# A change to a kernel

A Trainium2 kernel in raw Bass. Each change is traced through the code before it is run; then its result is given, and at the end why.

## The kernel

This version passes the check below. Parts that the changes do not touch are left out, as marked.

~~~python
from contextlib import ExitStack
import concourse.bass as bass
from concourse import mybir
ALU = mybir.AluOpType
ACT = mybir.ActivationFunctionType
F32 = mybir.dt.float32
F16 = mybir.dt.float16
I32 = mybir.dt.int32
U32 = mybir.dt.uint32
AX = mybir.AxisListType
RMAX = bass.bass_isa.ReduceOp.max
P = 128
# ... lines 13 to 22 left out
    def __init__(self, eng, sem, call, per, start=0):
        self.eng, self.sem, self.per, self.n = eng, sem, per, 0
# ... lines 25 to 40 left out
def cutter(arena):
    off = [0]
    def take(shape, dtype, at=None):
        n = 1
        for s in shape:
            n *= s
        words = n * (2 if dtype == F16 else 4) // 4
        a = off[0] if at is None else at
        if at is None:
            off[0] += words
        assert a + words <= arena.shape[1], (a + words, arena.shape)
        v = arena[:, a:a + words]
        if dtype != F32:
            v = v.bitcast(dtype)
        names = "abcdef"[:len(shape)]
        if len(shape) > 1:
            v = v.rearrange(f"p ({' '.join(names)}) -> p {' '.join(names)}",
                            **{names[i]: shape[i] for i in range(1, len(shape))})
        return v
    return take, off
class ExpertWeights:
    CH = 8
    SK = 6
    def __init__(self, nc, st, arena, at, w1, b1, w2):
        def sem(name):
            return st.enter_context(nc.semaphore(name))
        self.w1, self.b1, self.w2 = w1, b1, w2
        self.E, self.D, self.F = E, D, F = w1.shape
        self.KD, self.KF = D // P, F // P
        take, _ = cutter(arena[:, at:])
        self.w1s = take([2, self.KD * F], F16)
        self.w2s = None
# ... lines 73 to 75 left out
        self.wp2, self.s1, self.s2, self.inv1, self.inv2, self.hb, self.hp2, self.sh = (
            take([1], F32) for _ in range(8))
        self.en = take([E], F32)
# ... lines 79 to 84 left out
    def load(self, sp, e, second):
        D, F, KF = self.D, self.F, self.KF
        for c in range(4):
            if second:
                src = self.w2[bass.ds(e, 1), c * (F // 4):(c + 1) * (F // 4), :]\
                    .rearrange("o (j p) d -> p (o j) d", p=P)
                dst = self.raw.rearrange("p (j d) -> p j d", d=D)[:, c * (KF // 4):(c + 1) * (KF // 4), :]
            else:
                src = self.w1[bass.ds(e, 1), c * P:(c + 1) * P, :].rearrange("o p f -> (o p) f")
# ... lines 94 to 109 left out
    def scales(self, dve, u, second):
# ... lines 111 to 115 left out
        if second:
            s.step(dve.tensor_scalar(self.s2.bitcast(I32), wp2.bitcast(I32), -1, float((254 + TOP) << 23),
                                     ALU.mult, ALU.add))
            s.link(dve.tensor_scalar(self.inv2, wp2, hp2[:, 0:1], 2.0 ** (-2 * TOP), ALU.mult, ALU.mult))
            s.n += 2
            dve.sem_inc(self.s_step, 2)
        else:
            s.step(dve.tensor_scalar(self.s1.bitcast(I32), wp2.bitcast(I32), -1, float((254 + TOP) << 23),
                                     ALU.mult, ALU.add))
            s.link(dve.scalar_tensor_tensor(out=hb, in0=mw, scalar=float(self.D), in1=self.mb, op0=ALU.mult,
                                            op1=ALU.add))
            s.link(dve.tensor_scalar(hp2.bitcast(I32), hb.bitcast(I32), EXPONENT, None, ALU.bitwise_and))
            dve.tensor_scalar(self.inv1, wp2, 2.0 ** -TOP / LN_SCALE, None, ALU.mult)
            s.link(dve.tensor_scalar(self.sh.bitcast(I32), hp2.bitcast(I32), -1, float((254 + TOP) << 23),
                                     ALU.mult, ALU.add))
    def split(self, second):
        return (self.w2s, self.s2) if second else (self.w1s, self.s1)
    def high_part(self, act, u, c, second):
# ... lines 134 to 137 left out
        act.mul(w[:, 0, c * n:(c + 1) * n], self.raw[:, c * n:(c + 1) * n], sc[:, 0:1]).then_inc(self.s_hi, 1)
# ... lines 139 to 145 left out
class MergeOperands:
    def __init__(self, nc, st, arena, at, NB, w_qv, b_qv, g_x, g_f, w_r, b_r, hc):
        def sem(name):
            return st.enter_context(nc.semaphore(name))
        self.w_qv, self.b_qv, self.g_x, self.g_f, self.w_r, self.b_r, self.hc = w_qv, b_qv, g_x, g_f, w_r, b_r, hc
        self.D = D = w_qv.shape[1]
        self.KD = KD = D // P
        self.FT = FT = 3 * KD
        E = w_r.shape[1]
        take, off = cutter(arena)
        self.Wt = take([FT, 2, D], F16)
        late = take([2 * KD, D], F32)
        self.ft, self.x2 = [None] * 2, [None] * 2
        self.ft[0], self.x2[0] = take([3, 2, KD, 256], F16), take([2, D], F32)
# ... lines 160 to 162 left out
        self.ft[1], self.x2[1] = take([3, 2, KD, 256], F16), take([2, D], F32)
# ... lines 164 to 166 left out
        take, _ = cutter(arena[:, at:])
        self.bqb, self.brb = take([D], F32), take([E], F32)
        self.wr, self.wrs = take([KD, E], F32), take([KD, 2, E], F16)
        self.mx = take([5], F32)
        self.u, self.up2, self.sig, self.rp2, self.rsc = (take([1], F32) for _ in range(5))
        self.sc3 = take([3], F32)
        self.cY, self.cR, self.tx, self.tf, self.rw = (take([1], F32) for _ in range(5))
# ... lines 174 to 182 left out
    def load_feats(self, sp, feats, b, v):
        sp.dma_start_transpose(self.ft[v].rearrange("p f s k i -> p (f s k) i"),
                               feats[bass.ds(b * 256, 256)].rearrange("i f s d -> i (f s d)"))\
            .then_inc(self.f_loaded[v], 16)
    def load_x(self, sp, x, b, v):
        sp.dma_start(self.x2[v], x[bass.ds(b * 256, 256), :].rearrange("(q p) d -> p q d", p=P))\
# ... lines 189 to 195 left out
    def load_weights(self, eng, n):
        part = slice(n * self.KD, (n + 1) * self.KD)
        eng.dma_start(self.W[n], self.w_qv.rearrange("(c p) d -> p c d", p=P)[:, part, :])\
           .then_inc(self.w_loaded[n], 16)
    def sum_part(self, act, n):
# ... lines 201 to 204 left out
        act.activation(self.Wt.rearrange("p c s d -> p (c s d)")[:, 0:size],
# ... lines 206 to 215 left out
    def scales(self, dve):
# ... lines 217 to 220 left out
        s.link(dve.scalar_tensor_tensor(out=t1[:, 0:1], in0=mx[:, 3:4], scalar=32.0, in1=mx[:, 0:1],
                                        op0=ALU.mult, op1=ALU.add))
# ... lines 223 to 228 left out
        s.link(dve.tensor_scalar(sig.bitcast(I32), up2.bitcast(I32), -1, float((254 + TOP) << 23),
                                 ALU.mult, ALU.add))
# ... lines 231 to 234 left out
    def router_scale(self, dve):
# ... lines 236 to 241 left out
        s.link(dve.tensor_scalar(rsc.bitcast(I32), rp2.bitcast(I32), -1, float((254 + TOP) << 23),
                                 ALU.mult, ALU.add))
# ... lines 244 to 253 left out
    def fold_part(self, dve, k):
# ... lines 255 to 258 left out
        s.step(dve.scalar_tensor_tensor(out=self.W[0][:, k, :], in0=self.W[3][:, k, :],
                                        scalar=self.hcn[:, k:k + 1], in1=self.W[0][:, k, :], op0=ALU.mult,
                                        op1=ALU.add))
# ... lines 262 to 272 left out
    def high(self, act, n):
        k = self.ORDER[n]
        act.wait_ge(self.prep, self.scaled if k >= self.KD else self.folded)
        act.mul(self.Wt[:, k, 0, :], self.W[k // self.KD][:, k % self.KD, :], self.sc3[:, k // self.KD:k // self.KD + 1]).then_inc(self.w_hi, 1)
    def merge(self, pe, q, out):
        pe.wait_ge(self.f_loaded[0], 16)
        for n, k in enumerate(self.ORDER):
            pe.wait_ge(self.w_lo, n + 1)
            for s, r in ((0, 0), (0, 1), (1, 0)):
                mm = pe.matmul(out[:, q, :], self.ft[0][:, k // self.KD, s, k % self.KD, q * P:(q + 1) * P],
                               self.Wt[:, k, r, :], start=(n + s + r == 0), stop=(n == self.FT - 1 and s == 1))
        mm.then_inc(self.y_done, 1)
    def low(self, dve, n):
        k = self.ORDER[n]
        dve.wait_ge(self.w_hi, n + 1)
        dve.scalar_tensor_tensor(out=self.Wt[:, k, 1, :], in0=self.W[k // self.KD][:, k % self.KD, :],
                                 scalar=self.sc3[:, k // self.KD:k // self.KD + 1],
                                 in1=self.Wt[:, k, 0, :], op0=ALU.mult, op1=ALU.subtract).then_inc(self.w_lo, 1)
def attention(nc, st, ps, arena, cst, x, ctx, w_sim, b_sim, feats, rows, hc_out, mg):
    D = x.shape[1]
    KD = D // P
    NI, J = x.shape[0], ctx.shape[0]
# ... lines 295 to 312 left out
    take, off = cutter(arena)
    ctxT = take([2 * KD, JT * P], F16)
    qT = take([QT, 2 * KD, P], F16)
    assert off[0] == mg.queries
    qh = take([QT, 2, D], F16)
    eh = take([QT, 2, D], F16)
# ... lines 319 to 322 left out
    S = take([2, J + -J % 4], F32)
    assert off[0] >= mg.end
    at = off[0]
    ctxN = take([JT, 2, D], F16)
    raw = take([JT, D], F32, at + 4 * D)
    at = off[0]
    PT = take([LAST, 2 * TC, P], F16)
    junk = take([CW * TC], F16, at + 4 * D)
    PTl = take([3, P], F16)
    stage = take([2, 2, CW], F16)
    stl = take([3, P], F16)
    xs = take([XR, QT, D], F32)
    feat = take([2, 2, 2, D], F16)
    hq, ehs, tmp, acc = (take([D], F32) for _ in range(4))
    blank = take([rows.shape[1]], F32)
    wmx = take([2], F32)
    bound, qp2, qscale, qrow = (take([1], F32) for _ in range(4))
    ew, ewt = take([U], F32), take([QT], F32)
    csum, gp2, gscale, sinv, pscale = (take([NC], F32) for _ in range(5))
    gmax, gms = take([1], F32), take([1], F32)
    vmax, vp2, vinv, hqs = (take([1], F32) for _ in range(4))
# ... lines 344 to 348 left out
    gtop, ngt, f, fw = (take([1], F32) for _ in range(4))
    lneps, warm = take([1], F32), take([1], F32)
    ident, identf, onesf = cst["ident"], cst["identf"], cst["onesf"]
    hc, wtot, cinv_g = hc_out["hc"], hc_out["wtot"], hc_out["ctx_inv"]
    rowbuf = (row0, hq)
    psS = [ps[:, n, :] for n in range(4)]
    psO = [ps[:, 4 + n, :] for n in range(2)]
    psN = [ps[:, 4 + n, 0:NC] for n in range(2)]
    psV = ps[:, 7, 0:P]
    psT = [ps[:, 6 + n, :].bitcast(F16).rearrange("p (k i) -> p k i", i=P) for n in range(2)]
    psQ = ps[:, 3, :].bitcast(F16).rearrange("p (k i) -> p k i", i=P)
    psY_first = ps[:, 2:4, :]
    psX, psH = ps[:, 0, 0:P], ps[:, 1, 0:KD + 1]
    def sem(name):
        return st.enter_context(nc.semaphore(name))
# ... lines 364 to 377 left out
        sem(s) for s in ("qk_done", "scores_ready", "max_done", "m_step", "exp_done", "hi_done", "p_ready",
                         "l_step", "av_done"))
# ... lines 380 to 394 left out
    def xrow(b, q):
        return xs[:, bass.ds(b % XR, 1), q, :].rearrange("p o d -> p (o d)")
    def sync(sp):
        def load_x(b):
# ... lines 399 to 401 left out
            sp.dma_start(xs[:, bass.ds(b % XR, 1)].rearrange("p o q d -> p (o q) d"),
                         x[bass.ds(b * IB, IB), :].rearrange("(q p) d -> p q d", p=P)).then_inc(x_loaded, 16)
# ... lines 404 to 429 left out
        def store_e(b):
            sp.wait_ge(ln_lo, QT * (b + 1))
            apart(sp, sp_passed)
            sp.dma_start(feats[bass.ds(b * IB, IB), 0].rearrange("(q p) s d -> p q (s d)", p=P),
                         eh.rearrange("p q s d -> p q (s d)")).then_inc(e_out, 16)
        def store_f(u, par):
            sp.wait_ge(f_lo, 2 * u + 2)
            apart(sp, sp_passed)
            sp.dma_start(feats[bass.ds(u * P, P), 1:3].rearrange("p f s d -> p (f s d)"),
                         feat[:, par].rearrange("p f s d -> p (f s d)")).then_inc(f_out[par], 16)
        def blank_rows(t, n):
            sp.dma_start(rows.rearrange("(t p) c -> p t c", p=P)[:, bass.ds(t, n), :], bcast(blank, n))\
# ... lines 442 to 519 left out
        with sp.Fori(2, NB - 2) as b:
# ... lines 521 to 528 left out
    def gpsimd(pool):
# ... lines 530 to 540 left out
        pool.iota(blank[:, D:D + 1].bitcast(U32), pattern=[[0, 1]], base=NI, channel_multiplier=0)\
            .then_inc(made, 1)
        mg.reduce_max(pool)
    def vector(dve):
# ... lines 545 to 565 left out
        def norm_weight(b):
            s = Steps(dve, ew_step, b, EK)
            dve.wait_ge(ln_step, LK * (b + 1))
            for q in range(QT):
                if q:
                    s.wait()
                if isinstance(b, int):
                    s.step(dve.tensor_tensor_reduce(out=tmp, in0=xrow(b, q), in1=w1b, scale=1.0, scalar=0.0,
                                                    op0=ALU.mult, op1=ALU.add, accum_out=ewt[:, q:q + 1]))
                else:
                    dve.tensor_tensor(tmp, xrow(b, q), w1b, ALU.mult).then_inc(ew_made, 1)
                    dve.wait_ge(ew_made, QT * (b - 3) + q + 1)
                    s.step(dve.tensor_reduce(ewt[:, q:q + 1], tmp, AX.X, ALU.add))
            s.wait()
            s.step(dve.tensor_scalar(ew[:, bass.ds(b * QT, QT)], ewt, 1 / LN_SCALE, bs[:, 0:1], ALU.mult, ALU.add))
        def query_rows(u, b, q, row, at):
# ... lines 582 to 587 left out
            s.step(dve.scalar_tensor_tensor(out=row, in0=w23b[:, 0, :], scalar=qscale[:, 0:1], in1=row,
                                            op0=ALU.mult, op1=ALU.add))
# ... lines 590 to 592 left out
        def chunk_scale(c):
# ... lines 594 to 596 left out
            s.link(dve.tensor_scalar(p2.bitcast(I32), psN[c % 2][:, c:c + 1].bitcast(I32), 0.5, float(127 << 22),
                                     ALU.mult, ALU.add))
            s.link(dve.tensor_scalar(p2.bitcast(I32), p2.bitcast(I32), EXPONENT, None, ALU.bitwise_and))
            s.step(dve.tensor_scalar(gscale[:, c:c + 1].bitcast(I32), p2.bitcast(I32), -1, float((254 + TOP) << 23),
                                     ALU.mult, ALU.add))
            s.step(dve.tensor_scalar(sinv[:, c:c + 1], p2, qp2[:, 0:1], 2.0 ** (-2 * TOP), ALU.mult, ALU.mult))
        def common_scale():
# ... lines 604 to 606 left out
            s.link(dve.tensor_scalar(gms.bitcast(I32), gmax.bitcast(I32), -1, float((254 + TOP) << 23),
                                     ALU.mult, ALU.add))
# ... lines 609 to 611 left out
        def value_scale():
# ... lines 613 to 615 left out
            s.link(dve.tensor_scalar(vp2.bitcast(I32), vp2.bitcast(I32), 0.5, float(127 << 22), ALU.mult, ALU.add))
            s.link(dve.tensor_scalar(vp2.bitcast(I32), vp2.bitcast(I32), EXPONENT, None, ALU.bitwise_and))
            s.link(dve.tensor_scalar(vinv.bitcast(I32), vp2.bitcast(I32), -1, float(254 << 23), ALU.mult, ALU.add))
# ... lines 619 to 629 left out
        def tail_low():
            low = slice(COPIES[1], COPIES[1] + JR)
# ... lines 632 to 654 left out
        def row_sum(u, par):
            s = Steps(dve, l_step, u, 2)
            dve.wait_ge(exp_done, NC * (u + 1))
            s.link(dve.tensor_reduce(lt, ls[:, par, :], AX.X, ALU.add))
            s.step(dve.reciprocal(R[:, par:par + 1], lt))
        def pool_top(u, b, par):
# ... lines 661 to 664 left out
            s.link(dve.tensor_tensor(tz[:, 1:2], m[:, par:par + 1], ew[:, bass.ds(u, 1)], ALU.add))
            s.link(dve.tensor_tensor(new, tz[:, 0:1], tz[:, 1:2], ALU.max))
            s.step(dve.tensor_scalar(npool, new, -1.0, None, ALU.mult))
        def pool_rows(u, b, q):
# ... lines 669 to 672 left out
            s.step(dve.scalar_tensor_tensor(out=acc, in0=acc, scalar=rw[:, 0:1], in1=tmp, op0=ALU.mult, op1=ALU.add))
            s.step(dve.scalar_tensor_tensor(out=wt, in0=wt, scalar=rw[:, 0:1], in1=rw[:, 1:2], op0=ALU.mult,
                                            op1=ALU.add))
            s.step(dve.tensor_copy(tz[:, 0:1], new))
        def outputs(u, b, q):
# ... lines 678 to 680 left out
            s.link(dve.tensor_scalar(hq, psO[q], R[:, q:q + 1], hqs[:, 0:1], ALU.mult, ALU.mult))
# ... lines 682 to 765 left out
        s.link(dve.scalar_tensor_tensor(out=bound, in0=wmx[:, 1:2], scalar=32.0, in1=wmx[:, 0:1],
                                        op0=ALU.mult, op1=ALU.add))
        s.link(dve.tensor_scalar(bound, bound, TINY, None, ALU.max))
        s.link(dve.tensor_scalar(qp2.bitcast(I32), bound.bitcast(I32), EXPONENT, None, ALU.bitwise_and))
        s.link(dve.tensor_scalar(qscale.bitcast(I32), qp2.bitcast(I32), -1, float((254 + TOP) << 23),
                                 ALU.mult, ALU.add))
# ... lines 772 to 776 left out
        dve.tensor_copy(ident, identf).then_inc(eye, 1)
# ... lines 778 to 844 left out
        with dve.Fori(2, NB - 1) as b:
# ... lines 846 to 857 left out
    def scalar(act):
# ... lines 859 to 888 left out
        def scores(n, bank, par, c, freed=None):
# ... lines 890 to 1012 left out
        with act.Fori(2, NB - 1) as b:
# ... lines 1014 to 1024 left out
    def tensor(pe):
# ... lines 1026 to 1030 left out
        def turn(j):
# ... lines 1032 to 1034 left out
            for s in range(2):
                for k in range(KD):
                    mm = pe.transpose(psT[j % 2][:, s * KD + k, :], ctxN[:, j, s, k * P:(k + 1) * P], ident)
            mm.then_inc(ct_done, 1)
        def turn_query(q, out):
            pe.wait_ge(row_step, 2 * QT + q + 1)
            for s in range(2):
                for k in range(KD):
                    mm = pe.transpose(out[:, s * KD + k, :], qh[:, q, s, k * P:(k + 1) * P], ident)
            mm.then_inc(q0_done, 1)
# ... lines 1045 to 1051 left out
        def scores(bank, q, c):
            a, z = COLS[c]
            out = psS[bank][:, 0:z - a]
            for k in range(KD):
                for s, r in ((0, 0), (0, 1), (1, 0)):
                    mm = pe.matmul(out, qT[:, q, s * KD + k, :], ctxT[:, r * KD + k, a:z],
                                   start=(k == 0 and s + r == 0), stop=(k == KD - 1 and s == 1))
            mm.then_inc(qk_done, 1)
        def products(u, q, c, first=False):
# ... lines 1061 to 1064 left out
            for j in range(a, z):
                if j == JT - 1:
                    mm = pe.matmul(psO[q], PTl[:, 2, :], ctxN[:, j, 0, :], start=False, stop=True)
                    continue
                for s, r in ((0, 0), (0, 1), (1, 0)):
                    turned = PT[:, c, s * TC + j - a, :] if c < LAST else PTl[:, s, :]
                    mm = pe.matmul(psO[q], turned, ctxN[:, j, r, :], start=(j + s + r == 0), stop=False)
            mm.then_inc(av_done, 1)
# ... lines 1073 to 1099 left out
        sums(3)
        turn(2)
        turn_query(0, psQ)
        turn(3)
        sums(4)
        pe.wait_ge(q0_ready, 1)
        for v in range(2):
            pe.wait_ge(ct_out[v], 2)
        first_scores(0, 0)
        first_scores(0, 1)
        sums(5)
        first_scores(0, 2)
        turn_query(1, psT[0])
        sums(6)
        first_scores(0, 3)
        pe.wait_ge(q0_ready, QT)
        first_scores(1, 0)
        first_scores(0, 4)
        first_scores(1, 1)
        first_scores(0, 5)
        first_scores(0, 6)
        first_scores(1, 2)
        first_scores(1, 3)
        pe.wait_ge(common, 4)
        pe.wait_ge(g_step, GK * NC)
        pe.matmul(psV, vmax.broadcast_to([P, P]), identf, start=True, stop=True).then_inc(v_done, 1)
        first_scores(1, 4)
        first_scores(1, 5)
        first_scores(1, 6)
        half(1, 0, first=True)
        half(1, 1, first=True)
        with pe.Fori(2, NB) as b:
            half(b, 0)
            half(b, 1)
        for i in range(2):
            half(NB, i, last=True)
        pe.wait_ge(scores_ready, NC * U)
        for q in range(QT):
            mg.merge(pe, q, psY_first)
        pe.wait_ge(acc_step, 2 * U)
    return sync, gpsimd, vector, scalar, tensor
def merge_and_route(nc, st, ps, arena, cst, x, feats, rows, x1_out, mg, ew):
    D = x.shape[1]
    KD = D // P
    NI = x.shape[0]
    IB = 256
    NB, QT = NI // IB, IB // P
    E = ew.E
    CAP = rows.shape[0] // E
    NS = E * CAP
    FT = mg.FT
    ROW = rows.shape[1]
    MAXES = {4: 0, 5: 1, 6: 2, 7: 3}
    SCALED = 8
# ... lines 1154 to 1159 stand in the diff
    ft, x2 = mg.ft, mg.x2
    xn = take([QT, D], F32)
    row = [take([QT, ROW], F32) for _ in range(NR)]
    halves = [r.bitcast(F16) for r in row]
    xT = take([QT, 2, KD, P], F16)
    stats, mv = take([QT, 6], F32), take([QT, 2], F32)
    sd, rs, shift = take([QT], F32), take([QT], F32), take([QT], F32)
    lneps = take([1], F32)
    iota8, tok = take([E], F32), take([NI // P], U32)
    lg, lgx, ex = take([QT, E], F32), take([QT, E + 2], F32), take([QT, E + 2], F32)
    lsum, lr = take([QT], F32), take([QT], F32)
    g2 = take([QT, 2], F32)
    m8, ix = take([QT, 8], F32), take([QT, 8], U32)
    ixf, ixc = take([2, QT], F32), take([2, QT], F32)
    oh = take([2, QT, E], F32)
    mask = take([QT, E], F16)
    count = take([E], F32)
    base, pos, ohp = take([QT, E], F32), take([QT, E], F32), take([2, QT, E], F32)
    pk, kp, tot, away = (take([2, QT], F32) for _ in range(4))
    dsti = [take([2, QT], U32) for _ in range(NR)]
    wk, wsum, wi = take([QT, 2], F32), take([QT], F32), take([QT], F32)
    tri, ones = take([P], F16), take([P], F16)
    trif = take([P], F32)
    ident = cst["ident"]
    bqb, brb, wrs, cY, cR, tf = mg.bqb, mg.brb, mg.wrs, mg.cY, mg.cR, mg.tf
    psY, psY_first = [ps[:, 0:2, :], ps[:, 6:8, :]], ps[:, 2:4, :]
    psR = [ps[:, n, :].bitcast(F16).rearrange("p (c i) -> p c i", i=P) for n in (2, 5)]
    psG = ps[:, 3, 0:QT * E].rearrange("p (i e) -> p i e", e=E)
    psK = ps[:, 4, 0:2 * QT * E].rearrange("p (n e) -> p n e", e=E)
    psB = ps[:, 4, 0:P]
    def sem(name):
        return st.enter_context(nc.semaphore(name))
    made, start = sem("made2"), sem("start")
    f_loaded, x_loaded = mg.f_loaded, mg.x_loaded
    x_stored = [sem("x1_stored_0"), sem("x1_stored_1")]
    y_done = mg.y_done
    y_step, sd_done, hi_done, turned, xt_ready, logits, e_done, r_step, counted = (sem(s) for s in (
        "y_step", "sd_done", "row_hi", "turned", "xt_ready", "logits", "e_done", "r_step",
        "counted"))
    sent = [sem(f"sent_{r}") for r in range(NR)]
    sp_passed, dve_passed, bias_last = sem("sp_passed_2"), sem("dve_passed_2"), sem("bias_last")
    YQ = [QT + 1, QT + 3]
    YN = QT + 2 * QT + QT
    YK = YN + 2 + 2 * QT
    YL = 7
    YB = YK * (NB - 1)
    def earlier(b):
        return 16 * 2 * QT * (b // NR)
    R1 = 7 + 2 * QT
    RK = R1 + 20 + QT
    RB = RK * (NB - 1)
    RQ1, RQ = 9, 9 + 21
    def sync(sp):
        sp.dma_start(ew.b1n, ew.b1.rearrange("e (f p) -> (e f) p", p=P)).then_inc(ew.b1_loaded, 16)
        def store(b, v, n):
            sp.wait_ge(y_step, YK * b + YQ[1])
            apart(sp, sp_passed)
            sp.dma_start(x1_out[bass.ds(b * IB, IB), :].rearrange("(q p) d -> p q d", p=P), x2[v])\
# ... lines 1218 to 1221 left out
        with sp.Fori(0, NB // 2 - 1) as n:
# ... lines 1223 to 1235 left out
    def gpsimd(pool):
# ... lines 1237 to 1240 left out
        pool.iota(iota8, pattern=[[1, E]], base=0, channel_multiplier=0,
# ... lines 1242 to 1245 left out
        pool.iota(ew.en, pattern=[[1, E]], base=0, channel_multiplier=0,
# ... lines 1247 to 1249 left out
        def scatter(r, q):
            for k in range(2):
                pool.indirect_dma_start(
                    out=rows, out_offset=bass.IndirectOffsetOnAxis(ap=dsti[r][:, k, q:q + 1], axis=0),
                    in_=row[r][:, q, :], in_offset=None, bounds_check=NS - 1, oob_is_err=False)\
# ... lines 1255 to 1266 left out
    def vector(dve):
        def add_bias(b, v, q):
            s = Steps(dve, y_step, b, YK)
            s.n = q
            s.step(dve.tensor_tensor(x2[v][:, q, :], x2[v][:, q, :], bqb, ALU.add))
        def y_part(b, v, q, first=False):
# ... lines 1273 to 1276 left out
            s.link(dve.scalar_tensor_tensor(out=x2[v][:, q, :], in0=(psY_first if first else psY[v])[:, q, :], scalar=cY[:, 0:1],
                                            in1=x2[v][:, q, :], op0=ALU.mult, op1=ALU.add))
# ... lines 1279 to 1297 left out
        def route_1(base, qs, ready):
# ... lines 1299 to 1301 left out
            s.link(dve.scalar_tensor_tensor(out=lg[:, qs], in0=psG[:, qs], scalar=cR[:, 0:1], in1=bcast(brb, n),
                                            op0=ALU.mult, op1=ALU.add))
# ... lines 1304 to 1310 left out
            s.step(dve.tensor_tensor(lgx[:, qs, 0:E], lg[:, qs], spread(m8[:, qs, 0], E), ALU.subtract))
            s.step(dve.tensor_tensor(lgx[:, qs, E:E + 2], m8[:, qs, 0:2], spread(m8[:, qs, 0], 2), ALU.subtract))
            s.wait()
            s.link(dve.tensor_copy(ixf[:, :, qs], ix[:, qs, 0:2].rearrange("p q k -> p k q")))
            for k in range(2):
                s.step(dve.tensor_tensor(oh[:, k, qs], bcast(iota8, n), spread(ixf[:, k, qs], E), ALU.is_equal))
            s.wait()
            s.step(dve.tensor_tensor(mask[:, qs], oh[:, 0, qs], oh[:, 1, qs], ALU.add))
            return s
        def route_2(s, c, qs, b, exps, passed):
# ... lines 1321 to 1325 left out
            s.link(dve.tensor_reduce(lsum[:, qs], ex[:, qs, 0:E], AX.X, ALU.add))
            s.link(dve.reciprocal(lr[:, qs], lsum[:, qs]))
            s.step(dve.tensor_tensor(g2[:, qs], ex[:, qs, E:E + 2], spread(lr[:, qs], 2), ALU.mult))
            s.step(dve.tensor_scalar(ixc[:, :, qs], ixf[:, :, qs], float(CAP), None, ALU.mult))
# ... lines 1330 to 1332 left out
            s.step(dve.tensor_copy(info[:, :, 0:1].bitcast(U32).rearrange("p q o -> p (q o)"), tok[:, c]))
# ... lines 1334 to 1336 left out
            for q in range(first + 1, last + 1):
                s.link(dve.tensor_tensor(base[:, q, :], base[:, q - 1, :], psK[:, QT + q - 1, :], ALU.add))
            s.step(dve.tensor_tensor(count, base[:, last, :], psK[:, QT + last, :], ALU.add))
            s.link(dve.tensor_tensor(pos[:, qs], psK[:, qs], base[:, qs], ALU.add))
# ... lines 1341 to 1343 left out
            s.link(dve.tensor_reduce(pk[:, :, qs], ohp[:, :, qs], AX.X, ALU.add))
            s.step(dve.tensor_scalar(kp[:, :, qs], pk[:, :, qs], float(CAP), None, ALU.is_lt))
            s.step(dve.tensor_scalar(away[:, :, qs], pk[:, :, qs], float(CAP), FAR, ALU.is_ge, ALU.mult))
            s.link(dve.tensor_tensor(tot[:, :, qs], pk[:, :, qs], ixc[:, :, qs], ALU.add))
            s.step(dve.tensor_tensor(wk[:, qs], kp[:, :, qs].rearrange("p k q -> p q k"), g2[:, qs], ALU.mult))
            s.link(dve.tensor_tensor(dsti[r][:, :, qs], tot[:, :, qs], away[:, :, qs], ALU.add))
            s.link(dve.tensor_tensor(wsum[:, qs], wk[:, qs, 0], wk[:, qs, 1], ALU.add))
# ... lines 1351 to 1355 left out
        def route_1_of(c):
            s = route_1(RK * c, slice(0, QT), c + 1)
            assert s.n == R1
        def route_2_of(c):
            s = Steps(dve, r_step, c, RK)
            s.n = R1
            s = route_2(s, slice(c * QT, (c + 1) * QT), slice(0, QT), c, c + 1, c + 1)
            assert s.n == RK, (s.n, RK)
        def route_1_last(q):
            s = route_1(RB + RQ * q, slice(q, q + 1), NB + q)
            assert s.n == RQ1
        def route_2_last(q):
            s = Steps(dve, r_step, 0, RK, RB + RQ * q)
            s.n = RQ1
            s = route_2(s, slice((NB - 1) * QT + q, (NB - 1) * QT + q + 1), slice(q, q + 1), NB - 1, NB + q, NB + q)
            assert s.n == RQ, (s.n, RQ)
        def rows_last(q):
# ... lines 1373 to 1376 left out
            s.link(dve.scalar_tensor_tensor(out=x2[1][:, q, :], in0=psY[1][:, q, :], scalar=cY[:, 0:1],
                                            in1=x2[1][:, q, :], op0=ALU.mult, op1=ALU.add))
# ... lines 1379 to 1397 left out
        def body(b):
# ... lines 1399 to 1407 left out
            if b == NB - 2:
                dve.wait_ge(x_loaded[1], 16 * (NB // 2))
                for q in range(QT):
                    dve.tensor_tensor(x2[1][:, q, :], x2[1][:, q, :], bqb, ALU.add).then_inc(bias_last, 1)
# ... lines 1412 to 1493 left out
    def tensor(pe):
        def merge(b, v, q, k0, k1, old=True):
            if old and k0 == 0:
                pe.wait_ge(y_step, YK * (b - 2) + YQ[q])
            for k in range(k0, k1):
                for s, r in ((0, 0), (0, 1), (1, 0)):
                    mm = pe.matmul(psY[v][:, q, :], ft[v][:, k // KD, s, k % KD, q * P:(q + 1) * P], Wt[:, k, r, :],
                                   start=(k + s + r == 0), stop=(k == FT - 1 and s == 1))
            if k1 == FT:
                mm.then_inc(y_done, 1)
        def turn_tile(r, q):
            for s in range(2):
                for k in range(KD):
                    mm = pe.transpose(psR[q][:, s * KD + k, :],
                                      halves[r][:, q, s * D + k * P:s * D + (k + 1) * P], ident)
            mm.then_inc(turned, 1)
# ... lines 1510 to 1512 left out
                turn_tile(r, q)
        def router_tile(c, q):
            pe.wait_ge(xt_ready, QT * c + q + 1)
            for k in range(KD):
                for s, r in ((0, 0), (0, 1), (1, 0)):
                    mm = pe.matmul(psG[:, q, :], xT[:, q, s, k, :], wrs[:, k, r, :],
                                   start=(k + s + r == 0), stop=(k == KD - 1 and s == 1))
            return mm
        def router(c):
            for q in range(QT):
                mm = router_tile(c, q)
            mm.then_inc(logits, 1)
        def counts(c):
            pe.wait_ge(r_step, RK * c + R1)
            pe.matmul(psK[:, 0:QT, :], tri, mask, start=True, stop=True)
            pe.matmul(psK[:, QT:2 * QT, :], ones, mask, start=True, stop=True).then_inc(counted, 1)
        def turn_last(q):
            pe.wait_ge(y_step, YB + YL * (q + 1))
            turn_tile((NB - 1) % NR, q)
        def router_last(q):
            router_tile(NB - 1, q).then_inc(logits, 1)
        def counts_last(q):
            pe.wait_ge(r_step, RB + RQ * q + RQ1)
            pe.matmul(psK[:, q, :], tri, mask[:, q], start=True, stop=True)
            pe.matmul(psK[:, QT + q, :], ones, mask[:, q], start=True, stop=True).then_inc(counted, 1)
        def body(b, v, n, r, old=True):
            pe.wait_ge(f_loaded[v], 16 * (n + 1))
            merge(b, v, 0, 0, 6, old)
            if old:
                counts(b - 2)
            merge(b, v, 0, 6, FT, old)
            if not old:
                pe.wait_ge(ew.b1_loaded, 16)
                pe.transpose(psB, ew.b1n, cst["identf"]).then_inc(ew.b1_turned, 1)
            turn_rows(b - 1, r)
            merge(b, v, 1, 0, 6, old)
            router(b - 1)
            merge(b, v, 1, 6, FT, old)
        def last_body():
            b = NB - 1
            pe.wait_ge(f_loaded[1], 16 * (NB // 2))
            merge(b, 1, 0, 0, 5)
            counts(NB - 3)
            merge(b, 1, 0, 5, 9)
            turn_rows(NB - 2, (NB - 2) % NR)
            merge(b, 1, 0, 9, FT)
            router(NB - 2)
            merge(b, 1, 1, 0, 6)
            counts(NB - 2)
            merge(b, 1, 1, 6, 8)
            turn_last(0)
            merge(b, 1, 1, 8, 11)
            router_last(0)
            merge(b, 1, 1, 11, FT)
            counts_last(0)
# ... lines 1568 to 1579 stand in the diff
    CAP = rows.shape[0] // E
    ST = CAP // P
    HALF = CAP // 2
    ROW = rows.shape[1]
    NT = out.shape[0]
    take, off = cutter(arena[:, :EARLY])
    hT = take([KF, 2, CAP], F16)
    XT = take([2, KD, CAP], F16, off[0] + -off[0] % 16)
    off[0] += -off[0] % 16 + KD * CAP
    info = take([ST, 4], F32)
    h32 = [take([CAP], F32) for _ in range(2)]
    w2s = ew.w2s = take([2, KF * D], F16)
    w1s = ew.w1s
# ... lines 1593 to 1621 stand in the diff
        for r in sent:
            sp.wait_ge(r, 16 * rows_sent)
        turn_rows(0)
        load_info(0)
        load_b2(0)
        sp.wait_ge(s_lo, CH)
        ew.load(sp, 0, True)
        with sp.Fori(0, E - 1) as e:
            sp.wait_ge(a_step, AK * e + 5)
            apart(sp, sp_passed)
            load_info(e + 1)
            sp.wait_ge(s_lo, CH * (2 * e + 2))
            ew.load(sp, e + 1, False)
            sp.wait_ge(h_done, KF * (e + 1))
            turn_rows(e + 1)
            sp.wait_ge(s_lo, CH * (2 * e + 3))
            ew.load(sp, e + 1, True)
            sp.wait_ge(o_bias, ST * (e + 1))
# ... lines 1640 to 1646 stand in the diff
                    out=out, out_offset=bass.IndirectOffsetOnAxis(ap=tk[1][:, t:t + 1], axis=0),
                    in_=oa[t % 2], in_offset=None, bounds_check=NT - 1, oob_is_err=False,
                    compute_op=ALU.add).then_inc(added, 16)
                pool.wait_ge(added, 16 * (ST * e + t + 1))
                if t == 1 and more:
                    ew.reduce_max(pool, 2 * e + 2)
        with pool.Fori(0, E - 1) as e:
            ew.reduce_max(pool, 2 * e + 1)
# ... lines 1655 to 1660 stand in the diff
            dve.wait_ge(info_loaded, 16 * e + 16)
            s.step(dve.tensor_copy(tk[0], info[:, :, 0:1].bitcast(U32).rearrange("p t o -> p (t o)")))
            s.step(dve.tensor_scalar(eq, info[:, :, 3], en[:, bass.ds(e, 1)], None, ALU.is_equal))
            s.link(dve.tensor_tensor(da, info[:, :, 1], info[:, :, 2], ALU.subtract))
            s.link(dve.tensor_tensor(da, da, eq, ALU.mult))
            s.link(dve.tensor_tensor(al[0], da, info[:, :, 2], ALU.add))
        def keep_weights(e):
            s = Steps(dve, a_step, e, AK)
            s.n = 5
            s.step(dve.tensor_copy(al[1], al[0]))
            s.step(dve.tensor_copy(tk[1], tk[0]))
        def layer_1(e, first=False):
            for f in range(KF):
                n = e * KF + f
                if f == 14 and not first:
                    dve.wait_ge(added, 16 * ST * e)
                    keep_weights(e)
                if f < 4:
                    ew.max_part(dve, 2 * e + 1, f)
                if f == 5:
                    ew.scales(dve, 2 * e + 1, True)
                if 6 <= f < 6 + CH:
                    ew.low_part(dve, 2 * e + 1, f - 6, True)
                dve.wait_ge(h_hi, n + 1)
# ... lines 1685 to 1691 stand in the diff
                if t >= 2:
                    dve.wait_ge(o_scaled, n - 1)
                dve.wait_ge(o_done, n + 1)
                dve.scalar_tensor_tensor(out=o32[t % 2], in0=psO[:, t % 2, :], scalar=inv2[:, 0:1], in1=b2b,
                                         op0=ALU.mult, op1=ALU.add).then_inc(o_bias, 1)
                if more:
                    if t < 2:
                        ew.max_part(dve, 2 * e + 2, 2 * t)
                        ew.max_part(dve, 2 * e + 2, 2 * t + 1)
                    if t == 2:
                        ew.scales(dve, 2 * e + 2, False)
                    if t in (2, 3):
                        for c in range(4):
                            ew.low_part(dve, 2 * e + 2, 4 * (t - 2) + c, False)
        weights_of(0)
        keep_weights(0)
        layer_1(0, first=True)
        with dve.Fori(0, E - 1) as e:
# ... lines 1710 to 1716 stand in the diff
                n = e * KF + f
                act.wait_ge(h_done, n + 1)
                if f == 0:
                    act.wait_ge(s_step, SK * (2 * e + 1))
                if f >= 2:
                    act.wait_ge(h_lo, n - 1)
                act.activation(h32[f % 2].rearrange("p (h i) -> p h i", h=2), psH[:, f % 2], ACT.Gelu,
                               bias=b1T[:, bass.ds(n, 1)], scale=inv1[:, 0:1]).then_inc(g_done, 1)
                act.wait_ge(g_done, n + 1)
                act.mul(hT[:, f, 0, :], h32[f % 2], sh[:, 0:1]).then_inc(h_hi, 1)
# ... lines 1727 to 1733 stand in the diff
                        ew.high_part(act, 2 * e + 2, 4 * (t - 2) + c, False)
                act.wait_ge(o_bias, n + 1)
                if t >= 2:
                    act.wait_ge(added, 16 * (n - 1))
                act.mul(oa[t % 2], o32[t % 2], al[1][:, t:t + 1]).then_inc(o_scaled, 1)
        with act.Fori(0, E - 1) as e:
            layer_1(e)
# ... lines 1741 to 1746 stand in the diff
            for f in range(KF):
                n = e * KF + f
# ... lines 1749 to 1765 stand in the diff
                for f in range(KF):
                    if t == 0:
                        pe.wait_ge(h_lo, e * KF + f + 1)
                    for s, r in ((0, 0), (0, 1), (1, 0)):
                        mm = pe.matmul(psO[:, t % 2, :], hT[:, f, s, t * P:(t + 1) * P],
# ... lines 1771 to 1779 stand in the diff
    NI, D = x.shape
    E = w_r.shape[1]
    CAP = max(1, int(1.25 * NI / E))
    ROW = D + 4
    with ExitStack() as st:
        def sbuf(name, shape, dtype):
            return st.enter_context(nc.sbuf_tensor(name, shape, dtype))[:]
        arena = sbuf("arena", [P, 52400], F32)
        cst = {"ident": sbuf("ident", [P, P], F16), "identf": sbuf("identf", [P, P], F32),
               "onesf": sbuf("onesf", [P, P], F32)}
        pooled = sbuf("pooled", [P, 8], F32)
        hc = {"hc": pooled[:, 0:4], "wtot": pooled[:, 4:5], "ctx_inv": pooled[:, 5:6]}
        ps = st.enter_context(nc.psum_tensor("ps", [P, 8, 512], F32))
        feats = nc.dram_tensor("feats", [NI, 3, 2, D], F16, kind="Internal").ap()
        rows = nc.dram_tensor("rows", [E * CAP, ROW], F32, kind="Internal").ap()
        mg = MergeOperands(nc, st, arena, SMALL, NI // 256, w_qv, b_qv, g_x, g_f, w_r, b_r, hc)
        sp_1, pool_1, dve_1, act_1, pe_1 = attention(nc, st, ps, arena[:, :SMALL], cst, x, ctx, w_sim, b_sim, feats,
                                                    rows, hc, mg)
        ew = ExpertWeights(nc, st, arena, EARLY, w1, b1, w2)
        sp_2, pool_2, dve_2, act_2, pe_2, sent = merge_and_route(nc, st, ps, arena, cst, x, feats, rows, out, mg, ew)
        sp_3, pool_3, dve_3, act_3, pe_3 = experts(nc, st, ps, arena, cst, ew, b2, rows, out,
                                                  sent, 2 * (NI // P) // len(sent))
        block = st.enter_context(nc.Block())
        @block.sync
        def _(sp):
            sp_1(sp)
            sp_2(sp)
            sp_3(sp)
        @block.gpsimd
        def _(pool):
            pool_1(pool)
            pool_2(pool)
            pool_3(pool)
        @block.vector
        def _(dve):
            dve_1(dve)
            dve_2(dve)
            dve_3(dve)
        @block.scalar
        def _(act):
            act_1(act)
            act_2(act)
            act_3(act)
        @block.tensor
        def _(pe):
            pe_1(pe)
            pe_2(pe)
            pe_3(pe)
_INS = ['x', 'ctx_1024', 'g_xattn', 'g_ffn', 'L0_xattn_w_sim', 'L0_xattn_b_sim', 'L0_xattn_W_qv', 'L0_xattn_b_qv',
        'L0_ffn_w_router', 'L0_ffn_b_router', 'L0_ffn_w1', 'L0_ffn_b1', 'L0_ffn_w2', 'L0_ffn_b2']
def kernel(**inputs):
    import numpy as np
    import concourse.bacc as bacc
    from concourse.bass_utils import run_bass_kernel_spmd
# ... lines 1834 to 1843 left out
~~~

## The check

Each version is built for the chip and then run in the instruction-level simulator with its race detector on. The run must end, and the outputs must be finite and agree with the reference within bounds. A version can fail by a data race, a semaphore race, a deadlock, NaN or inf, wrong values, a read of memory that it has not written, or a refusal by the build. The simulator fills memory that was never written with NaN and refuses most reads of bytes that still belong to an earlier tile. The race detector takes semaphore waits and drains, with what follows from them, as order. Queue order serves between TensorE's matmuls and transposes, except in the row-tile case below; on another engine it does not order a compute instruction's write after an earlier compute instruction's read, whatever the distance. It also counts as data races, when nothing orders them, two engines on one PSUM bank and 32-partition quadrant, reads included; two matmuls from different row tiles of one tiling mode into one bank and quadrant; and two Pool instructions in which different Q7 cores both read or both write the same 16 partitions, the cores being counted from each operand's start partition. A wait on an engine's compute instruction covers its earlier compute instructions. Most reads of SBUF or PSUM bytes last written under another tensor's name are refused, padding included.

## Change 1, to the kernel above

~~~diff
--- before.py
+++ after.py
@@ -1154,6 +1154,7 @@
     SPLITS = {9: (0, 1), 10: (2, 3), 11: (4, 5), 12: (6, 7)}
     assert ew.CH == 8
     NR = 4
+    RUNS = 36
     FAR = 8192.0
     take, _ = cutter(arena[:, mg.end:EARLY])
     Wt = mg.Wt
@@ -1568,12 +1569,16 @@
             turn_last(1)
             router_last(1)
             counts_last(1)
+        def keep_running():
+            for _ in range(RUNS):
+                pe.matmul(psY[1][:, 0, :], ident, Wt[:, 0, 0, :], start=True, stop=True)
         body(1, 1, 0, 0, old=False)
         with pe.Fori(0, (NB - 4) // NR) as m:
             for i in range(NR):
                 body(NR * m + 2 + i, i % 2, 2 * m + 1 + i // 2, (1 + i) % NR)
         body(NB - 2, 0, NB // 2 - 1, (NB - 3) % NR)
         last_body()
+        keep_running()
     return sync, gpsimd, vector, scalar, tensor, sent
 def experts(nc, st, ps, arena, cst, ew, b2, rows, out, sent, rows_sent):
     E, D, F, KD, KF, CH, SK = ew.E, ew.D, ew.F, ew.KD, ew.KF, ew.CH, ew.SK
@@ -1593,29 +1598,31 @@
     b2b = take([D], F32)
     o32 = [take([D], F32) for _ in range(2)]
     oa = [take([D], F32) for _ in range(2)]
-    eq, da = take([ST], F32), take([ST], F32)
+    eq, da, ali, tkl = take([ST], F32), take([ST], F32), take([ST], F32), take([2], U32)
     al, tk = [take([ST], F32) for _ in range(2)], [take([ST], U32) for _ in range(2)]
     b1T, en, inv1, inv2, sh, s_step, s_lo = ew.b1T, ew.en, ew.inv1, ew.inv2, ew.sh, ew.s_step, ew.s_lo
     psH = ps[:, 0:4, 0:HALF].rearrange("p (v h) i -> p v h i", h=2)
-    psO = ps[:, 4:6, :]
+    psO, psL = ps[:, 4:6, :], ps[:, 6:8, 0:D // 2]
     def sem(name):
         return st.enter_context(nc.semaphore(name))
-    info_loaded, a_step = sem("info_loaded"), sem("a_step")
-    xt_loaded = [sem(f"xt_loaded_{h}") for h in range(2)]
+    info_loaded, a_step, last_made = sem("info_loaded"), sem("a_step"), sem("last_made")
+    xt_loaded = [[sem(f"xt_loaded_{h}_{r}") for r in range(2)] for h in range(2)]
     h_done, g_done, h_hi, h_lo = (sem(s) for s in ("h_done", "g_done", "h_hi", "h_lo"))
     o_done, o_bias, o_scaled, added, b2_loaded = (sem(s) for s in (
         "o_done", "o_bias", "o_scaled", "added", "b2_loaded"))
     sp_passed = sem("sp_passed_3")
     AK = 7
+    TL = ST - 1
     def sync(sp):
         def load_info(e):
             sp.dma_start(info, rows[bass.ds(e * CAP, CAP), D:D + 4].rearrange("(t p) c -> p t c", p=P))\
                 .then_inc(info_loaded, 16)
         def turn_rows(e):
             for h in range(2):
-                sp.dma_start_transpose(XT.rearrange("p s k c -> p (s k) c")[:, :, h * HALF:(h + 1) * HALF],
-                                       rows[bass.ds(e * CAP + h * HALF, HALF), 0:D].bitcast(F16))\
-                    .then_inc(xt_loaded[h], 16)
+                for r in range(2):
+                    sp.dma_start_transpose(XT[:, r, :, h * HALF:(h + 1) * HALF],
+                                           rows[bass.ds(e * CAP + h * HALF, HALF), r * D // 2:(r + 1) * D // 2].bitcast(F16))\
+                        .then_inc(xt_loaded[h][r], 16)
         def load_b2(e):
             sp.dma_start(b2b, b2[bass.ds(e, 1), :].partition_broadcast(P).rearrange("p o d -> p (o d)"))\
                 .then_inc(b2_loaded, 16)
@@ -1640,7 +1647,7 @@
             load_b2(e + 1)
     def gpsimd(pool):
         def add_rows(e, more=True):
-            for t in range(ST):
+            for t in range(ST if more else TL):
                 pool.wait_ge(o_scaled, ST * e + t + 1)
                 apart(pool, ew.pool_passed)
                 pool.indirect_dma_start(
@@ -1655,6 +1662,16 @@
             add_rows(e)
         ew.reduce_max(pool, 2 * E - 1)
         add_rows(E - 1, more=False)
+        pool.wait_ge(last_made, 4)
+        for c in range(2):
+            cols = slice(c * D // 2, (c + 1) * D // 2)
+            pool.wait_ge(o_scaled, ST * E + c)
+            pool.indirect_dma_start(
+                out=out.rearrange("n (c d) -> (n c) d", c=2),
+                out_offset=bass.IndirectOffsetOnAxis(ap=tkl[:, c:c + 1], axis=0),
+                in_=oa[TL % 2][:, cols], in_offset=None, bounds_check=2 * NT - 1, oob_is_err=False,
+                compute_op=ALU.add).then_inc(added, 16)
+        pool.wait_ge(added, 16 * (ST * E + 1))
     def vector(dve):
         def weights_of(e):
             s = Steps(dve, a_step, e, AK)
@@ -1685,7 +1702,7 @@
                 dve.scalar_tensor_tensor(out=hT[:, f, 1, :], in0=h32[f % 2], scalar=sh[:, 0:1],
                                          in1=hT[:, f, 0, :], op0=ALU.mult, op1=ALU.subtract).then_inc(h_lo, 1)
         def layer_2(e, more=True):
-            for t in range(ST):
+            for t in range(ST if more else TL):
                 n = e * ST + t
                 if t == 0:
                     dve.wait_ge(b2_loaded, 16 * (e + 1))
@@ -1710,7 +1727,18 @@
             layer_2(e)
             weights_of(e + 1)
             layer_1(e + 1)
+        dve.wait_ge(a_step, AK * E)
+        dve.tensor_scalar(ali, al[1], inv2[:, 0:1], None, ALU.mult).then_inc(last_made, 1)
+        for c in range(2):
+            dve.tensor_scalar(tkl[:, c:c + 1], tk[1][:, TL:TL + 1], 2.0, float(c), ALU.mult, ALU.add)               .then_inc(last_made, 1)
         layer_2(E - 1, more=False)
+        dve.wait_ge(last_made, 4)
+        dve.wait_ge(added, 16 * (ST * E - 2))
+        for c in range(2):
+            cols = slice(c * D // 2, (c + 1) * D // 2)
+            dve.wait_ge(o_done, ST * E + c)
+            dve.scalar_tensor_tensor(out=oa[TL % 2][:, cols], in0=psL[:, c, :], scalar=ali[:, TL:TL + 1],
+                                     in1=o32[TL % 2][:, cols], op0=ALU.mult, op1=ALU.add).then_inc(o_scaled, 1)
     def scalar(act):
         def layer_1(e):
             for f in range(KF):
@@ -1727,7 +1755,7 @@
                 if 5 <= f < 5 + CH:
                     ew.high_part(act, 2 * e + 1, f - 5, True)
         def layer_2(e, more=True):
-            for t in range(ST):
+            for t in range(ST if more else TL):
                 n = e * ST + t
                 if more and t in (2, 3):
                     for c in range(4):
@@ -1741,6 +1769,8 @@
             layer_2(e)
         layer_1(E - 1)
         layer_2(E - 1, more=False)
+        act.wait_ge(o_scaled, ST * E - 2)
+        act.mul(o32[TL % 2], b2b, al[1][:, TL:TL + 1]).then_inc(last_made, 1)
     def tensor(pe):
         def layer_1(e):
             pe.wait_ge(s_lo, CH * (2 * e + 1))
@@ -1749,17 +1779,17 @@
                 if f >= 2:
                     pe.wait_ge(g_done, n - 1)
                 for h in range(2):
-                    if f == 0:
-                        pe.wait_ge(xt_loaded[h], 16 * (e + 1))
-                    for k in range(KD):
-                        for s, r in ((0, 0), (0, 1), (1, 0)):
+                    for s, r in ((0, 0), (1, 0), (0, 1)):
+                        if f == 0 and s == 0:
+                            pe.wait_ge(xt_loaded[h][r], 16 * (e + 1))
+                        for k in range(KD):
                             mm = pe.matmul(psH[:, f % 2, h, :], w1s[:, s, k * F + f * P:k * F + (f + 1) * P],
                                            XT[:, r, k, h * HALF:(h + 1) * HALF],
-                                           start=(k + s + r == 0), stop=(k == KD - 1 and s == 1))
+                                           start=(k + s + r == 0), stop=(k == KD - 1 and r == 1))
                 mm.then_inc(h_done, 1)
-        def layer_2(e):
+        def layer_2(e, tiles):
             pe.wait_ge(s_lo, CH * (2 * e + 2))
-            for t in range(ST):
+            for t in range(tiles):
                 n = e * ST + t
                 if t >= 2:
                     pe.wait_ge(o_bias, n - 1)
@@ -1771,9 +1801,22 @@
                                        w2s[:, r, f * D:(f + 1) * D],
                                        start=(f + s + r == 0), stop=(f == KF - 1 and s == 1))
                 mm.then_inc(o_done, 1)
-        with pe.Fori(0, E) as e:
+        def last_tile():
+            t = ST - 1
+            for c in range(2):
+                cols = slice(c * D // 2, (c + 1) * D // 2)
+                for f in range(KF):
+                    for s, r in ((0, 0), (0, 1), (1, 0)):
+                        mm = pe.matmul(psL[:, c, :], hT[:, f, s, t * P:(t + 1) * P],
+                                       w2s[:, r, f * D + cols.start:f * D + cols.stop],
+                                       start=(f + s + r == 0), stop=(f == KF - 1 and s == 1))
+                mm.then_inc(o_done, 1)
+        with pe.Fori(0, E - 1) as e:
             layer_1(e)
-            layer_2(e)
+            layer_2(e, ST)
+        layer_1(E - 1)
+        layer_2(E - 1, ST - 1)
+        last_tile()
     return sync, gpsimd, vector, scalar, tensor
 def gated_layer(nc, x, ctx, g_x, g_f, w_sim, b_sim, w_qv, b_qv, w_r, b_r, w1, b1, w2, b2, out):
     x, ctx, out = (a.rearrange("o n d -> (o n) d") for a in (x, ctx, out))
~~~

### Trace

1. The hunks in order.
- `RUNS = 36`: a constant.
- `keep_running`: 36 matmuls into `psY[1][:, 0, :]` (bank 6) from `ident` and `Wt[:, 0, 0, :]`, issued after `last_body()`.
- New SBUF pieces `ali`, `tkl`; `psL = ps[:, 6:8, 0:D // 2]` (banks 6, 7); semaphore `last_made`; four `xt_loaded`; `TL = ST - 1`.
- `turn_rows`: two transposes per half, one per `r`.
- Pool `add_rows` stops at `TL` for the last expert; two half-row scatters follow.
- VectorE `layer_2` stops at `TL`; new writes of `ali`, `tkl`, `oa[TL % 2]`.
- ScalarE `layer_2` stops at `TL`; new write of `o32[TL % 2]`.
- TensorE `layer_1` reordered; last expert peeled; `last_tile` into `psL`.

2. Sizes. `psO[:, t % 2, :]` is a whole bank and takes `w2s[:, r, f * D:(f + 1) * D]`, so D = 512 and KD = 4. ST is not printed; `psH` holds `HALF` in one bank, so CAP ≤ 1024, and `t in (2, 3)` needs ST ≥ 4. Below N = ST·E, and the last tile has n = N−1.

3. Is bank 6 free when `keep_running` writes it? The last block has v = 1, so `merge(b, 1, 0, ...)` fills bank 6 and `rows_last(0)` reads `psY[1][:, q, :]` on VectorE. TensorE passes `pe.wait_ge(y_step, YB + YL * (q + 1))` in `turn_last(0)`, value YB + 7, the end of the seven steps of `rows_last(0)` and `norm_last(0)`; the PSUM read of `rows_last(0)` is a linked step printed near its start. `turn_last(1)` waits YB + 14. Both precede `keep_running`, so the read of bank 6 is complete. Bank 7 is not touched by these matmuls.

4. Is `Wt` still intact while `keep_running` reads it? `Wt = take([FT, 2, D], F16)` is the first cut of `arena`; `Wt[:, 0, 0, :]` is words 0 to 255. In `experts`, `hT = take([KF, 2, CAP], F16)` is also the first cut, so `hT[:, 0, 0, :]` starts at word 0. Its writer `act.mul(hT[:, f, 0, :], ...)` follows `act.wait_ge(h_done, n + 1)`, raised by a later matmul. The Trainium skill, page "PSUM — Partial Sum Buffer", states that matmuls start and complete in program order, so that wait covers the 36 reads. `XT` begins at KF·CAP words and `w2s` later, clear of words 0 to 255. Operands: `ident` [128,128] F16, moving [128,512] F16, fp32 output of one bank: legal.

5. Do the new matmuls disturb open groups? Each has `start=True, stop=True` in bank 6, where no group is open. `last_tile` opens bank 6 with `start=(f + s + r == 0)`, so the leftover data is overwritten. The halves c = 0, 1 sit in banks 6 and 7, so VectorE reading c = 0 after `o_done ≥ N` does not meet the matmuls of c = 1.

6. Transposes. A row holds D fp32 words = 2D halves; `r * D // 2` gives words 0..255 for r = 0 and 256..511 for r = 1, each 512 halves = KD·128. The destination `XT[:, r, :, h*HALF:...]` is [128, 4, HALF], the same slices as (s k) = 4r..4r+3 before. All four are issued from SP, one stream. Each has its own semaphore, reaching 16(e+1) at expert e; the reissue stands behind `sp.wait_ge(h_done, KF * (e + 1))`, which follows TensorE's waits, so no wait can be met by two increments.

7. TensorE `layer_1`. The pairs (0,0), (1,0), (0,1) are the same three products. At f = 0: (0,0) waits `xt_loaded[h][0]`, (1,0) reads r = 0 again, (0,1) waits `xt_loaded[h][1]`. `start` holds only at k = 0 of (0,0), `stop` at k = 3 of (0,1), the last. `h_done` counts are unchanged, and the peeled expert uses the same formulas with e = E−1.

8. Counts at the end. `o_done`: N−1 after `layer_2(E - 1, ST - 1)`, then N and N+1; VectorE waits `ST * E + c` = N, N+1. `o_scaled`: ScalarE brings it to N−1, VectorE to N and N+1; Pool waits N + c. `added`: 16(N−1), plus 32, equals `16 * (ST * E + 1)`. `last_made`: three from VectorE, one from ScalarE, both waiters ask for the total 4. No wait asks for more than arrives.

9. Can two engines' increments of `o_scaled` meet the same wait? Pool waits N−1 for tile N−2, meant to be ScalarE's last increment. VectorE's first increment follows `dve.wait_ge(last_made, 4)`, which needs ScalarE's `act.mul(o32[TL % 2], ...)`. That instruction is issued after ScalarE's last `o_scaled` mul, and a wait on an engine's compute instruction covers its earlier compute instructions. So the value N−1 is reached by ScalarE before VectorE adds. A detector that wants Pool's wait itself ordered before the next increment is not served: `dve.wait_ge(added, 16 * (ST * E - 2))` covers only tile N−3. The value passing N−1 is still always ScalarE's increment, so the wait has one meaning.

10. `o32[TL % 2]` written by ScalarE. Its previous tenant is tile N−3: written by VectorE (ScalarE waited `o_bias ≥ N−1` for tile N−2, which covers it) and read by ScalarE's own mul, whose increment is number N−2. `act.wait_ge(o_scaled, ST * E - 2)` closes that write after read. `b2b` of expert E−1: VectorE waited `b2_loaded ≥ 16E` before the `o_bias` that ScalarE waited on. `al[1]` came from `keep_weights` at f = 14 of VectorE's `layer_1`, earlier than that `o_bias` too.

11. `oa[TL % 2]` written by VectorE. Its last reader is the scatter of tile N−3, complete at `added` = 16(N−2), exactly the wait. Pool waits each scatter before the next, so that value has a single source. `ali` and `tkl` are written after `dve.wait_ge(a_step, AK * E)`, the seventh step of expert E−1, which covers `al[1]` and `tk[1]`; `last_made ≥ 4` precedes their readers on VectorE and Pool. `inv2` is made at f = 5, eleven trips earlier; the wait on `a_step` covers earlier VectorE instructions.

12. Values and scatter. The old result is (ps·inv2 + b2)·al; the new is ps·(al·inv2) + b2·al, equal up to rounding. Index 2·tk + c addresses half c of row tk in `(n c) d`. Blank rows carry NI from `pool.iota(..., base=NI)`, giving 2·NI + c, above `2 * NT - 1`, and are dropped. The integers are far below 2^24; the Trainium skill, page "VectorE: DVE Perf Modes", gives exactness in that range. The two scatters write disjoint columns, both after Pool's wait for tile N−2. A detector that books the whole of `out` per indirect write would flag them, since nothing waits between c = 0 and c = 1; the bytes themselves differ. Both add to `added`, and only the full total is awaited after the second issue. VectorE's and ScalarE's lower waits on `added` (at most 16(N−2)) lie before `o_scaled ≥ N`.

13. Weighing. No certain fault was found. The riskiest new access is the pair of unordered accumulating scatters into `out`, closed by the disjoint indices of `tkl`; next is the write of `oa[TL % 2]`, closed by `dve.wait_ge(added, 16 * (ST * E - 2))`, and the shared `o_scaled`, closed by `last_made ≥ 4`. A build refusal of the new transpose shape is a lesser possibility. The version is expected to pass.

Verdict before the run: it passes the check (chance of passing: 66 in 100).

### Result

The version passed the check.

## Why change 1 passed

A near version failed with a data race:

~~~text
PsumBankConflict: PSUM bank conflict (core 0): DVE READ(ps) and the earlier PE WRITE(ps) both use PSUM bank 4, partitions 0-31, and nothing orders them: the earlier instruction is PE instruction #12057 and engine DVE is only synchronized with PE instructions through #12037.
Prior Instruction I-9268 :  PE Matmult out=[dt.float32@ps_set+2304:[[4096, 128], [1, 256]]] in=[dt.float16@arena_set+39720:[[104800, 128], [1, 256]], dt.float16@arena_set+8192:[[104800, 128], [1, 128]]] start_tensor_calc=False stop_tensor_calc=False tile_size=(128, 128) tile_position=(0, 0) 
[cut]
~~~

From that version to this one:

~~~diff
--- before.py
+++ after.py
@@ -1603,5 +1603,5 @@
     b1T, en, inv1, inv2, sh, s_step, s_lo = ew.b1T, ew.en, ew.inv1, ew.inv2, ew.sh, ew.s_step, ew.s_lo
     psH = ps[:, 0:4, 0:HALF].rearrange("p (v h) i -> p v h i", h=2)
-    psO = ps[:, 4:6, :]
+    psO, psL = ps[:, 4:6, :], ps[:, 6:8, 0:D // 2]
     def sem(name):
         return st.enter_context(nc.semaphore(name))
@@ -1738,5 +1738,5 @@
             cols = slice(c * D // 2, (c + 1) * D // 2)
             dve.wait_ge(o_done, ST * E + c)
-            dve.scalar_tensor_tensor(out=oa[TL % 2][:, cols], in0=psO[:, TL % 2, cols], scalar=ali[:, TL:TL + 1],
+            dve.scalar_tensor_tensor(out=oa[TL % 2][:, cols], in0=psL[:, c, :], scalar=ali[:, TL:TL + 1],
                                      in1=o32[TL % 2][:, cols], op0=ALU.mult, op1=ALU.add).then_inc(o_scaled, 1)
     def scalar(act):
@@ -1803,11 +1803,10 @@
                 mm.then_inc(o_done, 1)
         def last_tile():
-            t, n = ST - 1, ST * E - 1
-            pe.wait_ge(o_bias, n - 1)
+            t = ST - 1
             for c in range(2):
                 cols = slice(c * D // 2, (c + 1) * D // 2)
                 for f in range(KF):
                     for s, r in ((0, 0), (0, 1), (1, 0)):
-                        mm = pe.matmul(psO[:, t % 2, cols], hT[:, f, s, t * P:(t + 1) * P],
+                        mm = pe.matmul(psL[:, c, :], hT[:, f, s, t * P:(t + 1) * P],
                                        w2s[:, r, f * D + cols.start:f * D + cols.stop],
                                        start=(f + s + r == 0), stop=(f == KF - 1 and s == 1))
~~~

The tightest place is the last tile, which is split into two column halves. VectorE reads half 0 after `dve.wait_ge(o_done, ST * E + c)` with c = 0, while TensorE goes straight on to half 1. The rule is stated by the check and by the Trainium skill, page "PSUM — Partial Sum Buffer": two engines on one bank and quadrant collide, even at disjoint columns. `psL = ps[:, 6:8, 0:D // 2]` keeps it right. Half 0 sits in bank 6 and half 1 in bank 7, so each read waits for the only group writing its bank.

The near version wrote both halves to `psO[:, t % 2, cols]` and read `psO[:, TL % 2, cols]`, one bank. The message names a DVE read and PE write I-9268 in bank 4. The output `ps_set+2304` equals 4·512 + 256, and its width is 256, so the write belongs to half 1 of `last_tile`. The read is that of half 0: DVE was synchronized only through #12037 and the write is #12057, whereas the wait for c = 1 covers every matmul of half 1.

The full-width tiles in `psO` are safe because each read waits for the whole bank's group, and `pe.wait_ge(o_bias, n - 1)` guards reuse from t = 2 on. On a chip the near version would likely collide (not run).

The trace in hindsight. The forecast was right. Step 5 decided it by placing the halves in banks 6 and 7, but step 13 left that access out of its ranking, although it was the one that broke the near version. Step 11's "eleven trips earlier" rested on KF = 16, which the code does not print. The operand offsets 8192 and 39720 in the message fit CAP = 640 and KF = 16, so the count holds for the trips f = 5 to 15 before `ali` is written. Step 3 rested on left-out lines of `rows_last`. The pass settles, for the checker only, the shared `o_scaled` (step 9), the two scatters without a wait (step 12) and the build of the new transposes.

To carry over. When a matmul output is split into column halves so that one half is evacuated while TensorE still writes the other, check that the halves lie in different PSUM banks. Disjoint columns of one bank and quadrant still conflict.
